# Constant setup for the node-phase bias matmuls, and the TensorE node loop that adds bias and multiplies by packed weights in two row halves

A Trainium2 kernel in raw Bass, reviewed for correctness before it was run.

## The reference

~~~python
import numpy as np
import jax
import jax.numpy as jnp
def _softmax(x, axis=-1):
    return jax.nn.softmax(x, axis=axis)
def _gelu(x):
    return jax.nn.gelu(x, approximate=True)
def _silu(x):
    return jax.nn.silu(x)
def _sigmoid(x):
    return jax.nn.sigmoid(x)
def _layernorm(x, axis=-1, eps=1e-05):
    m = jnp.mean(x, axis=axis, keepdims=True)
    v = jnp.var(x, axis=axis, keepdims=True)
    return (x - m) / jnp.sqrt(v + eps)
def _scatter_add(tgt, idx, src, axis=0):
    return tgt.at[idx].add(src)
def _segment_sum(src, seg, n):
    return jax.ops.segment_sum(src, seg, n)
kernel_name = 'mk_gnn_resnorm_d4_gnn_r64_58393f'
def setup_inputs(seed: int=0):
    np.random.seed(seed)
    _w = jnp.asarray
    def _rec_inputs():
        import jax
        import jax.numpy as jnp
        _gk = jax.random.key(seed)
        x = -0.0005121 + 1.001 * jax.random.normal(jax.random.fold_in(_gk, 1), (100000, 64), jnp.float32)
        src = jax.random.randint(jax.random.fold_in(_gk, 2), (25000,), 0, 100000, jnp.int32)
        dst = jnp.minimum((100000 * jax.random.uniform(jax.random.fold_in(_gk, 3), (25000,)) ** 2.0).astype(jnp.int32), 99999)
        _o = jnp.argsort(dst, stable=True)
        src = src[_o]
        dst = dst[_o]
        edge_attr_64 = 4.59472e-05 + 1.00006 * jax.random.normal(jax.random.fold_in(_gk, 12), (25000, 64), jnp.float32)
        return (x, src, dst, edge_attr_64)
    x, src, dst, edge_attr_64 = _rec_inputs()
    def _L0_gnn_setup():
        import jax, jax.numpy as jnp
        import numpy as np
        N_NODES = 50000
        N_EDGES = 12500
        HID = 64
        ALPHA = 0.5
        EPS = 0.1
        key = jax.random.key(seed)
        k1, k2, k3, k4 = jax.random.split(key, 4)
        h = jax.random.normal(k1, (N_NODES, HID), dtype=jnp.float32)
        gate_w = jax.random.normal(k2, (2 * HID, 1), dtype=jnp.float32) * 0.05
        gate_b = jnp.zeros((1,), dtype=jnp.float32)
        src = jax.random.randint(k3, (N_EDGES,), 0, N_NODES, dtype=jnp.int64 if jax.config.jax_enable_x64 else jnp.int32)
        dst = jax.random.randint(k4, (N_EDGES,), 0, N_NODES, dtype=jnp.int64 if jax.config.jax_enable_x64 else jnp.int32)
        return {'h': h, 'gate_w': gate_w, 'gate_b': gate_b, 'src': src, 'dst': dst}
    _L0_gnn_all = _L0_gnn_setup()
    _L0_gnn_in = {k: v for k, v in _L0_gnn_all.items() if k in ('gate_w', 'gate_b')}
    del _L0_gnn_all
    def _L1_gnn_setup():
        import jax, jax.numpy as jnp
        import numpy as np
        N_NODES = 50000
        N_EDGES = 12500
        def gat_layer(x, src, dst, W, a_s, a_d, b, concat):
            N = x.shape[0]
            H, C = a_s.shape
            h = (x @ W).reshape(N, H, C)
            alpha_s = jnp.einsum('nhc,hc->nh', h, a_s)
            alpha_d = jnp.einsum('nhc,hc->nh', h, a_d)
            logits = jax.nn.leaky_relu(alpha_s[src] + alpha_d[dst], 0.2)
            m = jax.ops.segment_max(logits, dst, num_segments=N)
            e = jnp.exp(logits - m[dst])
            s = jax.ops.segment_sum(e, dst, num_segments=N)
            a = e / s[dst]
            out = jax.ops.segment_sum(h[src] * a[:, :, None], dst, num_segments=N)
            out = out.reshape(N, H * C) if concat else out.mean(axis=1)
            return out + b
        key = jax.random.key(seed)
        ks = jax.random.split(key, 10)
        in_c, hid, heads, out_c = (64, 64, 2, 64)
        x = jax.random.normal(ks[0], (N_NODES, in_c), dtype=jnp.float32)
        edge_index = jax.random.randint(ks[1], (2, N_EDGES), 0, N_NODES, dtype=jnp.int64)
        sc = lambda f: 1.0 / np.sqrt(f)
        W1 = jax.random.normal(ks[2], (in_c, heads * hid), dtype=jnp.float32) * sc(in_c)
        as1 = jax.random.normal(ks[3], (heads, hid), dtype=jnp.float32) * sc(hid)
        ad1 = jax.random.normal(ks[4], (heads, hid), dtype=jnp.float32) * sc(hid)
        b1 = jnp.zeros((heads * hid,), dtype=jnp.float32)
        W2 = jax.random.normal(ks[5], (heads * hid, heads * out_c), dtype=jnp.float32) * sc(heads * hid)
        as2 = jax.random.normal(ks[6], (heads, out_c), dtype=jnp.float32) * sc(out_c)
        ad2 = jax.random.normal(ks[7], (heads, out_c), dtype=jnp.float32) * sc(out_c)
        b2 = jnp.zeros((out_c,), dtype=jnp.float32)
        return {'x': x, 'edge_index': edge_index, 'W1': W1, 'as1': as1, 'ad1': ad1, 'b1': b1, 'W2': W2, 'as2': as2, 'ad2': ad2, 'b2': b2}
    _L1_gnn_all = _L1_gnn_setup()
    _L1_gnn_in = {k: v for k, v in _L1_gnn_all.items() if k in ('W1', 'as1', 'ad1', 'b1', 'W2', 'as2', 'ad2', 'b2')}
    del _L1_gnn_all
    def _L2_gnn_setup():
        import jax, jax.numpy as jnp
        import numpy as np
        N_NODES = 50000
        N_EDGES = 12500
        FEAT_DIM = 64
        key = jax.random.key(seed)
        k1, k2, k3 = jax.random.split(key, 3)
        x = jax.random.normal(k1, (N_NODES, FEAT_DIM), dtype=jnp.float32)
        beta = jnp.ones((1,), dtype=jnp.float32)
        row_index = jnp.sort(jax.random.randint(k2, (N_EDGES,), 0, N_NODES, dtype=jnp.int32))
        col_index = jax.random.randint(k3, (N_EDGES,), 0, N_NODES, dtype=jnp.int32)
        return {'x': x, 'beta': beta, 'row_index': row_index, 'col_index': col_index}
    _L2_gnn_all = _L2_gnn_setup()
    _L2_gnn_in = {k: v for k, v in _L2_gnn_all.items() if k in ('beta',)}
    del _L2_gnn_all
    def _L3_gnn_setup():
        import jax, jax.numpy as jnp
        import numpy as np
        N_NODES = 100000
        N_EDGES = 1250000
        D = 64
        key = jax.random.key(seed)
        ks = jax.random.split(key, 8)
        x = jax.random.normal(ks[0], (N_NODES, D), dtype=jnp.float32)
        edge_index = jax.random.randint(ks[1], (2, N_EDGES), 0, N_NODES, dtype=jnp.int64)
        edge_attr = jax.random.normal(ks[2], (N_EDGES, D), dtype=jnp.float32)
        s = 1.0 / np.sqrt(D)
        Wl = jax.random.uniform(ks[3], (D, D), jnp.float32, -s, s)
        bl = jax.random.uniform(ks[4], (D,), jnp.float32, -s, s)
        Wn = jax.random.uniform(ks[5], (D, D), jnp.float32, -s, s)
        bn = jax.random.uniform(ks[6], (D,), jnp.float32, -s, s)
        return {'x': x, 'edge_index': edge_index, 'edge_attr': edge_attr, 'Wl': Wl, 'bl': bl, 'Wn': Wn, 'bn': bn}
    _L3_gnn_all = _L3_gnn_setup()
    _L3_gnn_in = {k: v for k, v in _L3_gnn_all.items() if k in ('Wl', 'bl', 'Wn', 'bn')}
    del _L3_gnn_all
    return {'x': x, 'src': src, 'dst': dst, 'edge_attr_64': edge_attr_64, 'L0_gnn_gate_w': _L0_gnn_in['gate_w'], 'L0_gnn_gate_b': _L0_gnn_in['gate_b'], 'L1_gnn_W1': _L1_gnn_in['W1'], 'L1_gnn_as1': _L1_gnn_in['as1'], 'L1_gnn_ad1': _L1_gnn_in['ad1'], 'L1_gnn_b1': _L1_gnn_in['b1'], 'L1_gnn_W2': _L1_gnn_in['W2'], 'L1_gnn_as2': _L1_gnn_in['as2'], 'L1_gnn_ad2': _L1_gnn_in['ad2'], 'L1_gnn_b2': _L1_gnn_in['b2'], 'L2_gnn_beta': _L2_gnn_in['beta'], 'L3_gnn_Wl': _L3_gnn_in['Wl'], 'L3_gnn_bl': _L3_gnn_in['bl'], 'L3_gnn_Wn': _L3_gnn_in['Wn'], 'L3_gnn_bn': _L3_gnn_in['bn']}
def reference(x, src, dst, edge_attr_64, L0_gnn_gate_w, L0_gnn_gate_b, L1_gnn_W1, L1_gnn_as1, L1_gnn_ad1, L1_gnn_b1, L1_gnn_W2, L1_gnn_as2, L1_gnn_ad2, L1_gnn_b2, L2_gnn_beta, L3_gnn_Wl, L3_gnn_bl, L3_gnn_Wn, L3_gnn_bn):
    import jax
    import jax.numpy as jnp
    def _L0_gnn_ref(h, gate_w, gate_b, src, dst):
        import jax, jax.numpy as jnp
        import numpy as np
        N_NODES = 50000
        N_EDGES = 12500
        HID = 64
        ALPHA = 0.5
        EPS = 0.1
        n_nodes = h.shape[0]
        n_edges = src.shape[0]
        deg = jax.ops.segment_sum(jnp.ones((n_edges,), h.dtype), dst, num_segments=n_nodes)
        norm = jnp.clip(deg, 1.0, None) ** (-0.5)
        b_node = jnp.zeros((n_nodes,), h.dtype)
        w_dst = gate_w[:h.shape[1], 0]
        w_src = gate_w[h.shape[1]:, 0]
        g = jnp.tanh(h[dst] @ w_dst + h[src] @ w_src + gate_b[0])
        e = g * (norm[dst] * norm[src] * ALPHA + (EPS - ALPHA) * b_node[dst] * b_node[src])
        z = jax.ops.segment_sum(h[src] * e[:, None], dst, num_segments=n_nodes)
        return z
    def _L1_gnn_ref(x, edge_index, W1, as1, ad1, b1, W2, as2, ad2, b2):
        import jax, jax.numpy as jnp
        import numpy as np
        N_NODES = 50000
        N_EDGES = 12500
        def gat_layer(x, src, dst, W, a_s, a_d, b, concat):
            N = x.shape[0]
            H, C = a_s.shape
            h = (x @ W).reshape(N, H, C)
            alpha_s = jnp.einsum('nhc,hc->nh', h, a_s)
            alpha_d = jnp.einsum('nhc,hc->nh', h, a_d)
            logits = jax.nn.leaky_relu(alpha_s[src] + alpha_d[dst], 0.2)
            m = jax.ops.segment_max(logits, dst, num_segments=N)
            e = jnp.exp(logits - m[dst])
            s = jax.ops.segment_sum(e, dst, num_segments=N)
            a = e / s[dst]
            out = jax.ops.segment_sum(h[src] * a[:, :, None], dst, num_segments=N)
            out = out.reshape(N, H * C) if concat else out.mean(axis=1)
            return out + b
        N = x.shape[0]
        loops = jnp.arange(N, dtype=edge_index.dtype)
        src = jnp.concatenate([edge_index[0], loops])
        dst = jnp.concatenate([edge_index[1], loops])
        h = gat_layer(x, src, dst, W1, as1, ad1, b1, concat=True)
        out = gat_layer(h, src, dst, W2, as2, ad2, b2, concat=False)
        return out
    def _L2_gnn_ref(x, beta, row_index, col_index):
        import jax, jax.numpy as jnp
        import numpy as np
        N_NODES = 50000
        N_EDGES = 12500
        FEAT_DIM = 64
        N = x.shape[0]
        eps = 1e-08
        xn = x * jax.lax.rsqrt(jnp.sum(x * x, axis=-1, keepdims=True) + eps)
        att = beta[0] * jnp.sum(xn[row_index] * xn[col_index], axis=-1)
        m = jax.ops.segment_max(att, row_index, num_segments=N)
        m = jnp.where(jnp.isfinite(m), m, 0.0)
        e = jnp.exp(att - m[row_index])
        denom = jax.ops.segment_sum(e, row_index, num_segments=N)
        alpha = e / jnp.maximum(denom[row_index], 1e-16)
        out = jax.ops.segment_sum(alpha[:, None] * x[col_index], row_index, num_segments=N)
        return out
    def _L3_gnn_ref(x, edge_index, edge_attr, Wl, bl, Wn, bn):
        import jax, jax.numpy as jnp
        import numpy as np
        N_NODES = 100000
        N_EDGES = 1250000
        D = 64
        src = edge_index[0]
        dst = edge_index[1]
        e_proj = edge_attr @ Wl + bl
        msg = jax.nn.relu(x[src] + e_proj)
        agg = jax.ops.segment_sum(msg, dst, num_segments=x.shape[0])
        return (x + agg) @ Wn + bn
    edge_index = jnp.stack([src, dst])
    x = _layernorm(x + _L0_gnn_ref(x, L0_gnn_gate_w, L0_gnn_gate_b, src, dst), axis=-1)
    x = _layernorm(x + _L1_gnn_ref(x, edge_index, L1_gnn_W1, L1_gnn_as1, L1_gnn_ad1, L1_gnn_b1, L1_gnn_W2, L1_gnn_as2, L1_gnn_ad2, L1_gnn_b2), axis=-1)
    x = _layernorm(x + _L2_gnn_ref(x, L2_gnn_beta, src, dst), axis=-1)
    x = _layernorm(x + _L3_gnn_ref(x, edge_index, edge_attr_64, L3_gnn_Wl, L3_gnn_bl, L3_gnn_Wn, L3_gnn_bn), axis=-1)
    return x
_drawn_inputs = setup_inputs
def setup_inputs(seed=0):
    import zlib
    import numpy as np
    out = dict(_drawn_inputs(seed))
    spreads = {'L1_gnn_b1': (0.0, 0.1), 'L1_gnn_b2': (0.0, 0.1)}
    factors = {'L1_gnn_ad1': 3.495, 'L1_gnn_ad2': 11.552, 'L3_gnn_bl': 5.354}
    for name, (base, spread) in spreads.items():
        noise = np.random.default_rng([zlib.crc32(name.encode()), seed]).standard_normal(out[name].shape)
        drawn = base * np.exp(spread * noise) if base else spread * noise
        out[name] = jnp.asarray(drawn.astype(out[name].dtype))
    for name, factor in factors.items():
        out[name] = (out[name] * factor).astype(out[name].dtype)
    return out
~~~

## The kernel before

This version failed with a data race:

~~~text
RaceCondition: Single-core race (core 0)
WRITE(ones_pair) without proper synchronization with prior op WRITE(ones_pair) which is DVE instruction #9, but this WRITE is only synchronized with DVE instructions through #0.
Prior Instruction I-177 : DVE Memset out=[dt.bfloat16@ones_pair_set:[[125, 128], [1, 125]]] mode=Const constant=0 
Current Instruction I-178 : DVE Memset out=[dt.bfloat16@ones_pair_set:[[125, 3], [1, 125]]] mode=Const constant=16256  update:S[s_v]++1
~~~

Parts that the change does not touch are left out, as marked.

~~~python
from contextlib import ExitStack
import concourse.bass as bass
from concourse import mybir
F32 = mybir.dt.float32
I32 = mybir.dt.int32
BF16 = mybir.dt.bfloat16
ALU = mybir.AluOpType
ACT = mybir.ActivationFunctionType
AX = mybir.AxisListType.X
NODES, EDGES, D, H = 100000, 25000, 64, 2
P = 125
NJ = NODES // P
ROWS = EDGES + NODES
J = EDGES // P
NC = 8
SPLIT = 112
ROWS_DONE = 2 * 16
PALL = 128
U = 2
EPS = 1e-5
START = (20, 40)
GROUPS = (0, 4, 9, 14, 19, 23, 25)
W1ROW, W2ROW = D + 5, 2 * D + 4
NW = W2ROW + 4 + D
SORT = 32768
LOW_BITS, SKIP_AT, SKIP, BASE, PAD_KEY = 15, 64768, 768, 256, 129600
assert EDGES <= 1 << LOW_BITS and ROWS <= PAD_KEY
FAR = 1 << 20
SCANS_BETWEEN = 2
FPS = 16
LOW = -1e38
# ... lines 32 to 55 left out
def skewed_by_two(eng, pairs_n, body):
    body(0, 0, True, False)
    for i in range(1, 4):
        body(i, i % 2, True, True)
    with eng.Fori(2, pairs_n // 2) as k:
        for q in range(2):
            body(2 * k + q, q, True, True)
    body(pairs_n, 0, False, True)
def skewed3(eng, pairs_n, body, chain=None):
    body(0, True, False, False)
    body(1, True, True, False)
    before = chain.n if chain else 0
    body(2, True, True, True)
    per = chain.n - before if chain else 0
    with eng.Fori(3, pairs_n) as i:
        if chain:
            total = chain.n
            chain.base, chain.n = (i - 3) * per + total, 0
        body(i, True, True, True)
        if chain:
            assert chain.n == per
    if chain:
        chain.base, chain.n = 0, total + (pairs_n - 3) * per
    body(pairs_n, False, True, True)
    body(pairs_n + 1, False, False, True)
def build(nc, x, src, dst, edge_attr, gate_w, gate_b, W1, as1, ad1, b1, W2, as2, ad2, b2, beta, Wl, bl, Wn, bn, out):
    ctx = ExitStack()
    with ctx:
        def sb(name, shape, dt=F32):
            return ctx.enter_context(nc.sbuf_tensor(name, shape, dt))
        def sem(name):
            return ctx.enter_context(nc.semaphore(name))
# ... lines 88 to 98 left out
        wa = sb("wa", [128, 4])
        node_w = sb("node_w", [128, NW])
        out_w = sb("out_w", [D, D])
        wn_pair = sb("wn_pair", [128, 128])
# ... lines 103 to 105 left out
        ones3 = sb("ones3", [3, 128], BF16)
        bias_parts = [sb(f"bias_parts{n}", [1, 3, w], BF16) for n, w in enumerate((D, D, NW))]
        node_bias = sb("node_bias", [128, 2 * NW], BF16)
        ones_pair = sb("ones_pair", [128, P], BF16)
        piece = sb("bias_part", [1, NW], BF16)
        rest = sb("bias_rest", [1, NW])
        wa_pair = sb("wa_pair", [128, 8])
        att1 = sb("att1", [128, 4, D])
# ... lines 114 to 116 left out
        wl_diag = sb("wl_diag", [128, 128])
        bias_row = sb("bias_row", [1, NW])
        r_x1 = [sb(f"r_x1{u}", [P, NC, W1ROW]) for u in range(U)]
        both_x_t = sb("x_t", [128, U * NC * P])
        x_t = [both_x_t[:, u * NC // 2 * P:(u + 1) * NC // 2 * P] for u in range(U)]
        row_mean = sb("row_mean", [128, 1])
        b1_col = sb("b1_col", [128, 1])
# ... lines 124 to 130 left out
        banks = ctx.enter_context(nc.psum_tensor("banks", [128, 8, 512], F32))
# ... lines 132 to 135 left out
        X1 = nc.dram_tensor("x1_rows", [ROWS, W1ROW], F32).ap()
        H2 = nc.dram_tensor("h2_rows", [ROWS, W2ROW], F32).ap()
        X2 = nc.dram_tensor("x2_rows", [ROWS, D], F32).ap()
        X3 = nc.dram_tensor("x3_rows", [ROWS, D], F32).ap()
        NORM = nc.dram_tensor("norm_rows", [NODES, 2], F32).ap()
        PLACES = nc.dram_tensor("edge_places", [2, EDGES], I32).ap()
        ED = nc.dram_tensor("x1_mixed_edge_rows", [EDGES, 2 * D], F32).ap()
        EP = nc.dram_tensor("edge_projections", [EDGES, D], F32).ap()
        SORTED = nc.dram_tensor("sorted_pairs", [2, SORT], I32).ap()
# ... lines 145 to 149 left out
        A = sb("edge_rows", [PALL, J * (W1ROW + D)])
# ... lines 151 to 184 left out
        def scatter(g, table, frm, idx, cols, done):
            for j in range(cols):
                g.indirect_dma_start(out=table, out_offset=bass.IndirectOffsetOnAxis(ap=idx[:, j:j + 1], axis=0),
                                     in_=frm[:, j, :] if len(frm.shape) == 3 else frm[:, j:j + 1], in_offset=None,
                                     bounds_check=last_row(g, table.shape[0]), oob_is_err=False).then_inc(done, 16)
        ALL = 16 * J
        s_ends, s_gx = sems("s_ends s_gx")
        s_made, s_const, s_w, s_wd, s_w1sb, s_mixp, s_pads = sems("s_made s_const s_w s_wd s_w1sb s_mixp s_pads")
        loads = [
            (w1_dup[0:D, :], W1), (w1_dup[D:128, :], W1),
            (w2_ext[:, 0:128], W2), (out_w[0:D, :], Wn),
            (att1[:, 0:2, :], as1.unsqueeze(0).to_broadcast([128, H, D])),
            (att1[:, 2:4, :], ad1.unsqueeze(0).to_broadcast([128, H, D])),
            (att2[:, 0:2, :], as2.unsqueeze(0).to_broadcast([128, H, D])),
            (att2[:, 2:4, :], ad2.unsqueeze(0).to_broadcast([128, H, D])),
            (b1_col[:, :], b1.unsqueeze(1)), (b2_row[:, :], b2.unsqueeze(0)), (bn_row[:, :], bn.unsqueeze(0)),
            (bn_all[:, :], bn.unsqueeze(0).to_broadcast([P, D])),
            (bl_row[:, :], bl.unsqueeze(0)),
            (gw[:, :, :], gate_w.rearrange("(s f) o -> o s f", s=2).to_broadcast([P, 2, D])),
            (gb[:, :], gate_b.unsqueeze(0).to_broadcast([P, 1])),
            (beta_all[:, :], beta.unsqueeze(0).to_broadcast([P, 1])),
        ]
        with nc.Block() as block:
            @block.sync
            def _(sp):
                sp.wait_ge(s_pads, 1)
                sp.dma_start(src_i[:, :], edges_of(src)).then_inc(s_ends, 16)
                sp.dma_start(dst_i[:, :], edges_of(dst)).then_inc(s_ends, 16)
                for to, frm in loads:
                    sp.dma_start(to, frm).then_inc(s_w, 16)
                sp.wait_ge(s_made, 1)
                for h in range(2):
                    half = slice(h * D, h * D + D)
                    sp.dma_start(wl_diag[half, half], Wl).then_inc(s_wd, 16)
                    sp.dma_start(wn_diag[half, half], Wn).then_inc(s_wd, 16)
                sp.wait_ge(s_made, 2)
                sp.dma_start(node_w[D:2 * D, :], node_w[0:D, :]).then_inc(s_wd, 16)
                for h in range(2):
                    for k in range(3):
                        sp.dma_start(node_bias[h * D + k:h * D + k + 1, :].rearrange("o (c f) -> o c f", f=NW),
                                     bias_parts[2][:, k].unsqueeze(1).to_broadcast([1, 2, NW])).then_inc(s_wd, 16)
                for h in range(2):
                    half = slice(h * D, h * D + D)
                    sp.dma_start(wn_pair[half, half], out_w[:, :]).then_inc(s_wd, 16)
                for to, frm, times, width in ((wn_bias, bias_parts[0], NC, D), (wl_bias, bias_parts[1], NC, D), (h2_bias, bias_parts[2], 3, W2ROW)):
                    for k in range(3):
                        sp.dma_start(to[k:k + 1, :].rearrange("o (c f) -> o c f", f=width),
                                     frm[:, k, 0:width].unsqueeze(1).to_broadcast([1, times, width])).then_inc(s_wd, 16)
                sp.wait_ge(s_wd, (4 + 1 + 6 + 2 + 9) * 16)
            @block.gpsimd
            def _(g):
                pool.link(g.memset(ident[:, :], 0.0))
                pool.link(g.affine_select(out=ident[:, :], in_=ident[:, :], compare_op=ALU.not_equal, fill=1.0,
                                          base=0, pattern=[[-1, 128]], channel_multiplier=1))
                g.memset(eps[:, :], EPS)
                g.memset(eps8[:, :], 1e-8).then_inc(s_const, 1)
                g.wait_ge(s_ends, 2 * 16)
                gather(g, xs_all, x, src_i_all, s_gx, range(START[0]))
            @block.vector
            def _(dve):
                for t in (src_i_all, dst_i_all, key_i_all, src_place_i_all):
                    done = dve.memset(t, 0)
                done.then_inc(s_pads, 1)
                for t in (scat_i_all, src_scat_i_all):
                    dve.memset(t, FAR)
                dve.memset(norm_place_all, 0.0)
                dve.memset(dst_place_i_all, 0)
                dve.memset(ones_pair[:, :], 0.0)
                for h in range(2):
                    v.link(dve.memset(ones_pair[h * D:h * D + 3, :], 1.0))
                for t in (node_bias, w1_t_diag, wl_diag, wa_pair, wn_pair):
                    dve.memset(t[:, :], 0.0)
                dve.memset(wn_diag[:, :], 0.0).then_inc(s_made, 1)
                dve.wait_ge(s_w, 16 * len(loads))
                def centre(rows, m):
                    v.link(dve.tensor_reduce(row_mean[0:rows, :], m, AX, ALU.add))
                    v.link(dve.tensor_scalar(row_mean[0:rows, :], row_mean[0:rows, :], 1.0 / D, None, ALU.mult))
                    v.link(dve.tensor_scalar(m, m, row_mean[0:rows, :], None, ALU.subtract))
                for k in range(4):
                    part = slice((k % H) * D, (k % H) * D + D)
                    v.link(dve.tensor_tensor(att_tmp[:, k, :], w1_dup[:, part], att1[:, k, :], ALU.mult))
                v.link(dve.tensor_reduce(wa[:, :], att_tmp[:, :, :], AX, ALU.add))
                for h in range(2):
                    half = slice(h * D, h * D + D)
                    dve.tensor_copy(wa_pair[half, 4 * h:4 * h + 4], wa[half, :])
                for k in range(4):
                    part = slice((k % H) * D, (k % H) * D + D)
                    v.link(dve.tensor_tensor(att_tmp[:, k, :], w2_ext[:, part], att2[:, k, :], ALU.mult))
                v.link(dve.tensor_reduce(w2_ext[:, 128:132], att_tmp[:, :, :], AX, ALU.add))
                for h in range(H):
                    centre(128, w2_ext[:, h * D:h * D + D])
                v.link(dve.tensor_tensor(w2_mean[:, :], w2_ext[:, 0:D], w2_ext[:, D:128], ALU.add))
                v.link(dve.tensor_scalar(w2_mean[:, :], w2_mean[:, :], 0.5, None, ALU.mult))
                dve.wait_ge(s_mixp, 1)
                v.link(dve.tensor_copy(w1_t[:, :], bank[0][:, 0:D]))
                for h in range(H):
                    half = slice(h * D, h * D + D)
                    done = dve.tensor_copy(w1_t_diag[half, half], w1_t[half, :])
                done.then_inc(s_w1sb, 1)
                dve.wait_ge(s_mixp, 2)
                y_cols = slice(W2ROW + 4, NW)
                v.link(dve.tensor_copy(heads_w[:, :], bank[3][:, 0:W2ROW]))
                v.link(dve.tensor_copy(node_w[0:D, 0:W2ROW], bank[1][0:D, 0:W2ROW]))
                v.link(dve.tensor_copy(node_w[0:D, W2ROW:W2ROW + 4], wa[0:D, :]))
                v.link(dve.tensor_tensor(node_w[0:D, y_cols], bank[1][0:D, W2ROW:W2ROW + D], ident[0:D, 0:D], ALU.add))
                centre(D, node_w[0:D, y_cols])
                v.link(dve.tensor_tensor(out_w[0:D, :], out_w[0:D, :], ident[0:D, 0:D], ALU.add))
                centre(D, out_w[0:D, :])
                v.link(dve.memset(bias_row[:, :], 0.0))
                v.link(dve.tensor_copy(bias_row[:, 0:W2ROW], bank[2][0:1, 0:W2ROW]))
                centre(1, b2_row[:, :])
                for cols in (slice(0, D), slice(D, 2 * D)):
                    v.link(dve.tensor_tensor(bias_row[:, cols], bias_row[:, cols], b2_row[:, :], ALU.add))
                v.link(dve.tensor_tensor(bias_row[:, y_cols], bank[2][0:1, W2ROW:W2ROW + D], b2_row[:, :], ALU.add))
                centre(1, bias_row[:, y_cols])
                centre(1, bn_row[:, :])
                v.link(dve.memset(ones3[:, :], 1.0))
                for row, to, w in ((bn_row, bias_parts[0], D), (bl_row, bias_parts[1], D), (bias_row, bias_parts[2], NW)):
                    v.link(dve.tensor_copy(rest[:, 0:w], row[:, 0:w]))
                    for k in range(3):
                        v.link(dve.tensor_copy(piece[:, 0:w], rest[:, 0:w]))
                        v.link(dve.tensor_copy(to[:, k], piece[:, 0:w]))
                        v.link(dve.tensor_tensor(rest[:, 0:w], rest[:, 0:w], piece[:, 0:w], ALU.subtract))
                for u in range(U):
                    done = dve.memset(r_x1[u][:, :, D:D + 1], 1.0)
                done.then_inc(s_made, 1)
            @block.tensor
            def _(pe):
                pe.wait_ge(s_w, 16 * len(loads))
                pe.wait_ge(s_const, 1)
                pe.transpose(bank[0][:, 0:D], w1_dup[0:D, :], ident[0:D, 0:D]).then_inc(s_mixp, 1)
                pe.wait_ge(s_w1sb, 1)
                pe.matmul(bank[3][:, 0:W2ROW], w1_t_diag[:, :], w2_ext[:, :], start=True, stop=True)
                for rows, w in ((bank[1][0:D, :], w1_t[:, :]), (bank[2][0:1, :], b1_col[:, :])):
                    pe.matmul(rows[:, 0:W2ROW], w, w2_ext[:, :], start=True, stop=True)
                    done = pe.matmul(rows[:, W2ROW:W2ROW + D], w, w2_mean[:, :], start=True, stop=True)
                done.then_inc(s_mixp, 1)
        def rowbuf(name, width, n=U):
# ... lines 323 to 336 left out
        NCH = NJ // NC
# ... lines 338 to 353 left out
        def rows_dma(sp, to, frm, done):
            for part in (slice(0, SPLIT), slice(SPLIT, P)):
                sp.dma_start(to[part, :], frm[part, :]).then_inc(done, 16)
        def node_rows(t, i, u, width):
# ... lines 358 to 362 left out
        def transposed_act(u):
            return nc.scalar.copy(x_t[u], bank[4 + u][:, 0:NC // 2 * P])
        def add_bias(pe, to, bias):
            pe.matmul(to, ones3[:, 0:P], bias, start=True, stop=False)
        sn = phase("node", "centred squares squares2 var var2 dev dev2 x1 turned turned_sb x1_rows product terms row x2", "loaded x1_out h2_out x2_out")
        product = [banks[0:P, 2 * h:2 * h + 2, 0:2 * NW].rearrange("p b (c w) -> p b c w", w=NW) for h in range(2)]
        NPAIRS = NCH // 2
        def half(t, h):
# ... lines 371 to 421 left out
                        dve.tensor_tensor(x1_in[u][:, :, 0:D], n_c[u][:, :, :], wide(n_r[u][:, :]), ALU.mult).then_inc(sn.x1, 1)
                if a:
                    for u in range(U):
                        dve.wait_ge(sn.loaded[u], ROWS_DONE * i + ROWS_DONE)
                        v.link(dve.tensor_reduce(n_mean[u][:, :], n_in[u][:, :, :], AX, ALU.add))
                        v.link(dve.tensor_scalar(n_mean[u][:, :], n_mean[u][:, :], -1.0 / D, None, ALU.mult))
                        dve.tensor_tensor(n_c[u][:, :, :], n_in[u][:, :, :], wide(n_mean[u][:, :]), ALU.add).then_inc(sn.centred, 1)
                if c:
                    for u in range(U):
                        dve.wait_ge(sn.squares2, 4 * k + 2 * u + 2)
                        dve.tensor_reduce(n_var2[u][:, :], n_out[u][:, :, :], AX, ALU.add).then_inc(sn.var2, 1)
                    for u in range(U):
                        dve.wait_ge(sn.dev2, 2 * k + u + 1)
                        v.link(dve.reciprocal(n_r2[u][:, :], n_sd2[u][:, :]))
                        if not is_at(i, 2):
                            dve.wait_ge(sn.x2_out[u], ROWS_DONE * k)
                        dve.wait_ge(sn.row, 4 * k + 2 * u + 2)
                        dve.tensor_tensor(r_x2[u][:, :, :], e_dup[u][:, :, 0, :], wide(n_r2[u][:, :]), ALU.mult).then_inc(sn.x2, 1)
            skewed3(nc.vector, NPAIRS, body, v)
        def nodes_act(act):
            def body(i, a, b, c):
                j, k = i - 1, i - 2
                if b:
                    for u in range(U):
                        act.wait_ge(sn.var, 2 * j + u + 1)
                        nc.scalar.activation(n_sd[u][:, :], n_var[u][:, :], ACT.Sqrt, bias=eps[0:P, :]).then_inc(sn.dev, 1)
                for u in range(U):
                    if c:
                        act.wait_ge(sn.x1_rows, 2 * k + u + 1)
                        for h in range(2):
                            act.wait_ge(sn.product, 4 * k + 2 * u + h + 1)
                            y = product[h][:, :, :, W2ROW + 4:NW]
                            nc.scalar.copy(half(r_x1[u][:, :, D + 1:W1ROW], h), product[h][:, :, :, W2ROW:W2ROW + 4]).then_inc(sn.terms, 1)
                            nc.scalar.activation(half(n_out[u][:, :, :], h), y, ACT.Square, scale=D ** -0.5).then_inc(sn.squares2, 1)
                            if h == 0 and not is_at(i, 2):
                                act.wait_ge(sn.x2, 2 * k - 1 + u)
                                act.wait_ge(sn.h2_out[u], ROWS_DONE * k)
                            nc.scalar.copy(half(e_dup[u][:, :, 0, :], h), y)
                            nc.scalar.copy(half(r_h2[u][:, :, :], h), product[h][:, :, :, 0:W2ROW]).then_inc(sn.row, 1)
                    if b:
                        act.wait_ge(sn.turned, 2 * j + u + 1)
                        transposed_act(u).then_inc(sn.turned_sb, 1)
                if a:
                    for u in range(U):
                        act.wait_ge(sn.centred, 2 * i + u + 1)
                        nc.scalar.activation(flat(n_sq[u][:, :, :]), flat(n_c[u][:, :, :]), ACT.Square, scale=D ** -0.5).then_inc(sn.squares, 1)
                if c:
                    for u in range(U):
                        act.wait_ge(sn.var2, 2 * k + u + 1)
                        nc.scalar.activation(n_sd2[u][:, :], n_var2[u][:, :], ACT.Sqrt, bias=eps[0:P, :]).then_inc(sn.dev2, 1)
            skewed3(nc.scalar, NPAIRS, body)
        def nodes_pe(pe):
            def body(i, a, b, c):
                j, k = i - 1, i - 2
                for u in range(U):
                    if c:
                        pe.wait_ge(sn.turned_sb, 2 * k + u + 1)
                        for h in range(2):
                            if u or not is_at(i, 2):
                                pe.wait_ge(sn.row, 4 * k - 1 + 2 * u + h)
                            for b in range(2):
                                pe.matmul(bank[2 * h + b][0:P, 0:2 * NW], ones_pair[b * D:b * D + D, :], node_bias[b * D:b * D + D, :], start=True, stop=False)
                            for n in range(2):
                                at = (2 * h + n) * P
                                for b in range(2):
                                    rows = slice(b * D, b * D + D)
                                    done = pe.matmul(product[h][:, b, n, :], x_t[u][rows, at:at + P], node_w[rows, :], start=False, stop=n == 1)
                            done.then_inc(sn.product, 1)
                    if b:
                        pe.wait_ge(sn.x1, 2 * j + u + 1)
                        transposed_rows(pe, x1_in[u], u).then_inc(sn.turned, 1)
            skewed3(nc.tensor, NPAIRS, body)
        assert ROWS // P // NC % 2
        sx3 = phase("x3", "squares var dev x3", "loaded stored")
        X3CH = ROWS // P // NC
        def x3_sp(sp):
            def load(i, u):
                rows_dma(sp, flat(r_x2[u][:, :, :]), node_rows(X2, i, u, D), sx3.loaded[u])
            def store(i, u):
                rows_dma(sp, node_rows(X3, i, u, D), flat(n_out[u][:, :, :]), sx3.stored[u])
            for u in range(U):
                load(0, u)
            with nc.sync.Fori(1, X3CH // 2) as i:
                for u in range(U):
                    sp.wait_ge(sx3.x3, 2 * i - 1 + u)
                    load(i, u)
                    store(i - 1, u)
            for u in range(U):
                sp.wait_ge(sx3.x3, X3CH - 2 + u)
                if u < X3CH % 2:
                    load(X3CH // 2, u)
                store(X3CH // 2 - 1, u)
            sp.wait_ge(sx3.x3, X3CH)
            store(X3CH // 2, 0)
        def x3_stored(eng):
            for u in range(U):
                eng.wait_ge(sx3.stored[u], ROWS_DONE * ((X3CH + 1 - u) // 2))
        def x3_dve(dve):
            def body(i, us):
                for u in us:
                    dve.wait_ge(sx3.squares, turn(i, 1, 0, u, us))
                    dve.tensor_reduce(n_var[u][:, :], n_sq[u][:, :, :], AX, ALU.add).then_inc(sx3.var, 1)
                for u in us:
                    dve.wait_ge(sx3.dev, turn(i, 1, 0, u, us))
                    v.link(dve.reciprocal(n_r[u][:, :], n_sd[u][:, :]))
                    if not is_first(i):
                        dve.wait_ge(sx3.stored[u], ROWS_DONE * i)
                    dve.tensor_tensor(n_out[u][:, :, :], r_x2[u][:, :, :], wide(n_r[u][:, :]), ALU.mult).then_inc(sx3.x3, 1)
            pairs(nc.vector, X3CH, body, v)
        def x3_act(act):
            def body(i, us):
                for u in us:
                    act.wait_ge(sx3.loaded[u], ROWS_DONE * i + ROWS_DONE)
                    nc.scalar.activation(flat(n_sq[u][:, :, :]), flat(r_x2[u][:, :, :]), ACT.Square, scale=D ** -0.5).then_inc(sx3.squares, 1)
                for u in us:
                    act.wait_ge(sx3.var, turn(i, 1, 0, u, us))
                    nc.scalar.activation(n_sd[u][:, :], n_var[u][:, :], ACT.Sqrt, bias=eps[0:P, :]).then_inc(sx3.dev, 1)
            pairs(nc.scalar, X3CH, body)
        so = phase("out", "turned turned_sb y squares copied var dev row", "loaded0 loaded1 stored0 stored1")
        so_loaded, so_stored = (so.loaded0, so.loaded1), (so.stored0, so.stored1)
        o_in, o_out = (n_c, n_in), (n_out, r_x2)
        assert NPAIRS % 2 == 0
        def out_load(sp, i, q):
            for u in range(U):
                if not is_first(i) and not is_at(i, 1):
                    sp.wait_ge(so.turned, 2 * i - 3 + u)
                rows_dma(sp, flat(o_in[q][u][:, :, :]), node_rows(X3[EDGES:ROWS], i, u, D), so_loaded[q][u])
# ... lines 549 to 563 left out
        def out_pe(pe):
            def body(i, q, a, b):
                if b:
                    for u in range(U):
# ... lines 568 to 571 left out
                        for c in range(NC // 2):
                            done = pe.matmul(y_bank(1 - q, u)[:, c * 128:(c + 1) * 128], n_t[u][:, c * P:(c + 1) * P], wn_pair[:, :],
                                             start=False, stop=c == NC // 2 - 1)
                        done.then_inc(so.y, 1)
                if a:
# ... lines 577 to 600 left out
        def out_dve(dve, start, end):
# ... lines 602 to 613 left out
            if start == 0:
                for q in range(2):
                    body(0, q, True)
            first, links = max(start // 2, 1), v.n
            with nc.vector.Fori(first, end // 2) as k:
                v.base, v.n = (k - first) * 2 * U + links, 0
                for q in range(2):
                    body(k, q, False)
            v.base, v.n = 0, links + (end // 2 - first) * 2 * U
        prev_i, next_i = plane("prev_i", I32), plane("next_i", I32)
# ... lines 624 to 641 left out
        ECH = J // NC
# ... lines 643 to 735 left out
        SW = NC + 1
# ... lines 737 to 752 left out
        SF, SLOT_BITS = SORT // 128, SORT.bit_length() - 1
        F_BITS = SF.bit_length() - 1
# ... lines 755 to 760 left out
        FULL = EDGES // SF
# ... lines 762 to 771 left out
        STEPS = list(sort_steps())
        CUTS = [0, STEPS.index(("direct", F_BITS + 1)), STEPS.index(("direct", F_BITS + 4)), len(STEPS)]
        PARTS = list(zip(CUTS, CUTS[1:]))
# ... lines 775 to 833 left out
        def sort_pe(pe, part):
            now = 0
            for what, _ in STEPS[part[0]:part[1]]:
                if what == "turn":
                    crossings["pe"] += 1
                    pe.wait_ge(s_tin, crossings["pe"])
                    for h in range(SF // 128):
                        part = slice(h * 128, h * 128 + 128)
                        ins = pe.transpose(bank[0][:, part], k_srt[now][:, part], ident[:, :])
                    ins.then_inc(s_tout, 1)
# ... lines 844 to 846 left out
        ORDER_DONE = (5 * 16, (5 + 6) * 16, (5 + 6 + 5) * 16)
# ... lines 848 to 939 left out
        def transpose_pairs(pe, frm, to):
            for c in range(NC // 2):
                done = pe.transpose(to[:, c * P:(c + 1) * P], flat(frm[:, 2 * c:2 * c + 2, :]), ident[0:P, 0:P])
            return done
        def product_pairs(pe, u, w, to, alone=True):
            for c in range(NC // 2):
                done = pe.matmul(to[0:P, c * 128:(c + 1) * 128], n_t[u][:, c * P:(c + 1) * P], w[:, :], start=alone, stop=alone or c == NC // 2 - 1)
# ... lines 947 to 981 left out
        def project_pe(pe):
            def product(i):
                u = i % 2
                pe.wait_ge(sp_.turned_sb, i + 1)
# ... lines 986 to 988 left out
                for c in range(NC // 2):
                    done = pe.matmul(bank[6 + u][0:P, c * 128:(c + 1) * 128], p_t[u][:, c * P:(c + 1) * P], wl_diag[:, :], start=False, stop=c == NC // 2 - 1)
                done.then_inc(sp_.y, 1)
            for i in range(ECH):
# ... lines 993 to 999 left out
                if i:
                    product(i - 1)
            product(ECH - 1)
        def project_act(act):
            def row(i):
# ... lines 1005 to 1029 left out
        with nc.Block() as block:
            @block.gpsimd
            def _(g):
# ... lines 1033 to 1042 left out
                g.indirect_dma_start(out=X1, out_offset=bass.IndirectOffsetOnAxis(ap=first_scat_i[:, :], axis=0), in_=first_x1, in_offset=None,
                                     bounds_check=last_row(g, ROWS), oob_is_err=False).then_inc(s_first, 16)
                g.wait_ge(s_first, 2 * 16)
            @block.sync
# ... lines 1047 to 1059 left out
            def _(dve):
# ... lines 1061 to 1079 left out
                def step(i):
                    if i < ECH:
                        c, t = slice(i * NC, i * NC + NC), ring[i % 4]
                        mean = n_mean[i % 2]
                        if i:
# ... lines 1085 to 1105 left out
                for n, (start, end) in enumerate(groups):
                    a, b = start * NC, end * NC
                    c = slice(a, b)
                    dve.wait_ge(s_got[n], got_done(n, 1))
                    dots(xd, 0, heads[0], (start, end))
# ... lines 1111 to 1143 left out
            def _(act):
# ... lines 1145 to 1174 left out
                for n, (start, end) in enumerate(groups):
                    c = slice(start * NC, end * NC)
                    act.wait_ge(s0.tanh_in, n + 1)
                    nc.scalar.activation(heads[0][:, c], heads[0][:, c], ACT.Tanh, bias=gb[:, :]).then_inc(s0.tanh, 1)
# ... lines 1179 to 1189 left out
            def _(pe):
                nodes_pe(pe)
                project_pe(pe)
                def products(i):
# ... lines 1194 to 1197 left out
                    for c in range(NC // 2):
                        done = pe.matmul(bank[2 + u][0:P, 8 * c:8 * c + 8], n_t[u][:, c * P:c * P + P], wa_pair[:, :], start=True, stop=True)
                    done.then_inc(s0.terms, 1)
                for i in range(ECH):
# ... lines 1202 to 1210 left out
                pe.wait_ge(s0.row, ECH)
                pe.matmul(bank[2][0:P, 0:8], n_t[1][:, 0:P], wa_pair[:, :], start=True, stop=True).then_inc(s0.terms, 1)
        crossings["bank"] = bank[0]
        s1 = phase("att1", "args exps repeated own x turned turned_sb h2 row", "loaded mixed stored")
        xa = rows_of(0, W1ROW)
        turned_pair = [[t[:, :] for t in n_t], [o1_t[:, b * (NC // 2 * P):(b + 1) * (NC // 2 * P)] for b in range(2)]]
        SHARE = 2 * J // 5
        GPSIMD_COLS, VECTOR_COLS = slice(0, SHARE), slice(SHARE, J)
# ... lines 1219 to 1221 left out
        GCOLS = NC * max(end - start for start, end in groups)
# ... lines 1223 to 1230 left out
        LAST = NC * (groups[-1][1] - groups[-1][0])
# ... lines 1232 to 1247 left out
        def running_softmax(dve, s, rows, at, n):
            a, b = (NC * c for c in groups[n])
            c, w = slice(a, b), b - a
            if n:
                was = NC * (groups[n - 1][1] - groups[n - 1][0])
# ... lines 1253 to 1281 left out
        def merge_own(dve, s, n, share):
            a, b = (NC * c for c in groups[n])
            c, w = slice(a, b), b - a
            dve.wait_ge(s.exps, 2 * n + 2)
            for h in range(H):
# ... lines 1287 to 1303 left out
        def sum_chunk(dve, s, i, start, rows_of_head):
            c, w = slice(i * NC, i * NC + NC), slice((i - start) * NC, (i - start) * NC + NC)
            if i:
                v.link(dve.tensor_copy(all_sums[:, :, :, 0], all_sums[:, :, :, NC]))
# ... lines 1308 to 1312 left out
        def factors_act(act, s, i, start):
            if i >= 2:
                act.wait_ge(s.x, i - 1)
            w = slice((i - start) * NC, (i - start) * NC + NC)
            repeat_act(factors[i % 2][0], run[:, 0, w])
            repeat_act(factors[i % 2][1], run[:, 1, w], s.repeated)
# ... lines 1319 to 1370 left out
        with nc.Block() as block:
            @block.gpsimd
            def _(g):
# ... lines 1374 to 1382 left out
                g.indirect_dma_start(out=H2, out_offset=bass.IndirectOffsetOnAxis(ap=first_scat_i[:, :], axis=0), in_=first_row, in_offset=None,
                                     bounds_check=last_row(g, ROWS), oob_is_err=False).then_inc(s_first, 16)
                g.wait_ge(s_first, 4 * 16)
            @block.vector
            def _(dve):
# ... lines 1388 to 1391 left out
                for n, (start, end) in enumerate(groups):
# ... lines 1393 to 1395 left out
                    for i in range(start, end):
                        u, w = i % 2, slice((i - start) * NC, (i - start) * NC + NC)
                        sum_chunk(dve, s1, i, start, both)
                        parts = (n_sq[u], n_in[u])
# ... lines 1400 to 1422 left out
            def _(pe):
# ... lines 1424 to 1433 left out
                def heads_chunk(i):
# ... lines 1435 to 1438 left out
                    for c in range(NC):
# ... lines 1440 to 1442 left out
                        done = pe.matmul(h2_slot(c), turned_pair[u][c // 4][:, c % 4 * P:c % 4 * P + P], heads_w[:, :],
                                         start=False, stop=c % 3 == 2 or c == NC - 1)
                    done.then_inc(s1.h2, 1)
                for start, end in groups:
# ... lines 1447 to 1457 left out
                add_bias(pe, bank[4][0:P, 0:W2ROW], h2_bias[:, 0:W2ROW])
                pe.matmul(bank[4][0:P, 0:W2ROW], turned_pair[0][0][:, 0:P], heads_w[:, :], start=False, stop=True).then_inc(s1.h2, 1)
            @block.scalar
            def _(act):
# ... lines 1462 to 1537 left out
        with nc.Block() as block:
            @block.gpsimd
            def _(g):
# ... lines 1541 to 1550 left out
                g.indirect_dma_start(out=X2, out_offset=bass.IndirectOffsetOnAxis(ap=first_scat_i[:, :], axis=0), in_=first_x2, in_offset=None,
                                     bounds_check=last_row(g, ROWS), oob_is_err=False).then_inc(s_first, 16)
                g.wait_ge(s_first, 8 * 16)
            @block.vector
            def _(dve):
# ... lines 1556 to 1560 left out
                def step(i, start):
                    u = i % 2
                    if i < ECH:
                        w = slice((i - start) * NC, (i - start) * NC + NC)
                        sum_chunk(dve, s2, i, start, both)
                        if i >= 2:
# ... lines 1567 to 1773 left out
        OUT_CUTS = (8, 18, 28, 38, 44, 46)
        def edges_dma(sp, to, table, n, done):
            rows = table[0:EDGES].rearrange("(p j) f -> p j f", p=P)
            cols = slice(groups[n][0] * NC, groups[n][1] * NC)
            for part in (slice(0, SPLIT), slice(SPLIT, P)):
                sp.dma_start(to[part, cols, :], rows[part, cols, :]).then_inc(done, 16)
        with nc.Block() as block:
# ... lines 1781 to 1809 left out
            def _(dve):
# ... lines 1811 to 1814 left out
                def message(n):
                    cols = slice(groups[n][0] * NC, groups[n][1] * NC)
                    dve.wait_ge(s_got[n], got_done(n, 6))
                    dve.wait_ge(s4.loaded[n % 2], ROWS_DONE * (n // 2 + 1))
# ... lines 1819 to 1871 left out
_INS = ['x', 'src', 'dst', 'edge_attr_64', 'L0_gnn_gate_w', 'L0_gnn_gate_b', 'L1_gnn_W1', 'L1_gnn_as1', 'L1_gnn_ad1', 'L1_gnn_b1', 'L1_gnn_W2', 'L1_gnn_as2', 'L1_gnn_ad2', 'L1_gnn_b2', 'L2_gnn_beta', 'L3_gnn_Wl', 'L3_gnn_bl', 'L3_gnn_Wn', 'L3_gnn_bn']
def kernel(**inputs):
# ... lines 1874 to 1876 left out
    from concourse.bass_utils import run_bass_kernel_spmd
    nc = bacc.Bacc("TRN2", target_bir_lowering=False, num_devices=1)
    arrays, args = {}, []
    for name in _INS:
        a = np.ascontiguousarray(inputs[name])
        arrays[f"in_{name}_dram"] = a
        args.append(nc.dram_tensor(f"in_{name}_dram", a.shape, mybir.dt.from_np(a.dtype), kind="ExternalInput").ap())
    out = nc.dram_tensor("out_dram", (100000, 64), mybir.dt.float32, kind="ExternalOutput").ap()
# ... lines 1885 to 1888 left out
~~~

## The change

The node phase multiplies pairs of transposed row chunks by a weight matrix held twice, once in partitions 0–63 and once in 64–127, so that each half of the array fills its own PSUM bank. A bf16 matmul first seeds each bank with the bias, held as three bf16 parts in rows 0–2 and 64–66 of `node_bias`, whose other rows are zero. The change fills `ones_pair` with 1.0 in one memset, since zero rows of `node_bias` already contribute nothing. It also names the loop over the two halves `odd`, so that it no longer shares a name with the stage flag `b`.

~~~diff
--- before.py
+++ after.py
@@ -248,11 +248,9 @@
                 for t in (scat_i_all, src_scat_i_all):
                     dve.memset(t, FAR)
                 dve.memset(norm_place_all, 0.0)
                 dve.memset(dst_place_i_all, 0)
-                dve.memset(ones_pair[:, :], 0.0)
-                for h in range(2):
-                    v.link(dve.memset(ones_pair[h * D:h * D + 3, :], 1.0))
+                dve.memset(ones_pair[:, :], 1.0)
                 for t in (node_bias, w1_t_diag, wl_diag, wa_pair, wn_pair):
                     dve.memset(t[:, :], 0.0)
                 dve.memset(wn_diag[:, :], 0.0).then_inc(s_made, 1)
                 dve.wait_ge(s_w, 16 * len(loads))
@@ -478,15 +476,15 @@
                         pe.wait_ge(sn.turned_sb, 2 * k + u + 1)
                         for h in range(2):
                             if u or not is_at(i, 2):
                                 pe.wait_ge(sn.row, 4 * k - 1 + 2 * u + h)
-                            for b in range(2):
-                                pe.matmul(bank[2 * h + b][0:P, 0:2 * NW], ones_pair[b * D:b * D + D, :], node_bias[b * D:b * D + D, :], start=True, stop=False)
+                            for odd in range(2):
+                                pe.matmul(bank[2 * h + odd][0:P, 0:2 * NW], ones_pair[odd * D:odd * D + D, :], node_bias[odd * D:odd * D + D, :], start=True, stop=False)
                             for n in range(2):
                                 at = (2 * h + n) * P
-                                for b in range(2):
-                                    rows = slice(b * D, b * D + D)
-                                    done = pe.matmul(product[h][:, b, n, :], x_t[u][rows, at:at + P], node_w[rows, :], start=False, stop=n == 1)
+                                for odd in range(2):
+                                    rows = slice(odd * D, odd * D + D)
+                                    done = pe.matmul(product[h][:, odd, n, :], x_t[u][rows, at:at + P], node_w[rows, :], start=False, stop=n == 1)
                             done.then_inc(sn.product, 1)
                     if b:
                         pe.wait_ge(sn.x1, 2 * j + u + 1)
                         transposed_rows(pe, x1_in[u], u).then_inc(sn.turned, 1)
~~~

## The check

The check is the build for the chip, then a run in the instruction-level simulator with its race detector on. The run must end, and the outputs must be finite and agree with the reference within bounds. The ways it can end:

A. it passes
B. a data race: two accesses to the same memory (SBUF, PSUM or DRAM) that nothing orders, a PSUM bank conflict among them
C. a semaphore race: a wait that different increments can meet, or an increment or clear that is not ordered with a wait and can change what the wait sees
D. deadlock or hang: instructions wait on each other for ever, whether the build finds the cycle, the simulator stops, or the run times out
E. NaN or inf turns up in an output or on the way
F. wrong values: finite, but they differ from the reference by more than the check allows
G. a read of memory that was never written or still holds another tile's data, or an access out of bounds
H. the build refuses the kernel: no space, an operand or instruction that the hardware rules do not allow, or a check of the builder such as low-precision accumulation
I. the chip stops the program with an error

## The review, before the run

**The reported race.** The old code wrote `ones_pair` with an unlinked zero memset and then wrote ones over parts of it. `v.link` orders what follows an instruction, so the first overwrite had nothing before it. Now `dve.memset(ones_pair[:, :], 1.0)` is the only write. Its only reader is `nodes_pe`, in a later `nc.Block`. Other setup constants cross that boundary the same way, for example `eps`, which GpSimd writes and ScalarE reads.

**Links removed.** Two `v.link` calls are gone. The counter `v.n` is kept by the helper, and `skewed3` takes differences of it, so no absolute count is baked in. The next memsets go to separately named tensors. The overlapping write to `wa_pair` comes after linked `att_tmp` products that follow its memset. `w1_t_diag` is likewise covered.

**Value of the bias product.** `node_bias` is zeroed over all 128 × 400 elements. SP then waits `s_made` ≥ 2 and writes rows `h * D + k` for k in 0..2. With all-ones weights, each 64-row contraction yields the sum of the three parts plus 61 zeros, the same sum as before. No row is unwritten, so no NaN can enter. SP's final count, 4 + 1 + 6 + 2 + 9 = 22 transfers, matches the loops.

**Flag shadowing.** In the old body, `for b in range(2)` left `b == 1`. The last call, `body(pairs_n + 1, False, False, True)`, would then have entered `if b:` and waited for `sn.x1` values that never come. With `odd`, `b` stays False there. Both inner loops and the `product[h][:, odd, n, :]` index are renamed, and no stale use remains in the body.

**PSUM banks.** Rows 0–63 write only bank 2h and rows 64–127 write only bank 2h + 1, for bias and product alike. This respects the rule on the Trainium skill's PSUM page that different row tiles must not write one bank and quadrant together. The bias matmul has `start=True` over columns 0:400 (2·NW, NW = 200). The two products then accumulate at 0:200 and 200:400, with stop on the second. Clearing is per bank, so the order is right. The output and projection loops also set stop only on the last slice.

**Reuse of product banks.** Use (k, u, h) must follow the ScalarE reads of the previous u. That use raises `sn.row` to 4k + 2(u−1) + h + 1 = 4k − 1 + 2u + h, exactly the wait. Only k = 0, u = 0 skips it. `done` is the last matmul of each half; the Trainium skill's TensorE page says matmuls complete in program order, so one increment covers both banks.

**x_t and banks 4/5.** ScalarE waits for both `sn.product` counts of (k, u) before `transposed_act(u)` overwrites `x_t[u]`. PE waits `sn.turned_sb` 2k + u + 1 before transposing into bank 4 + u again. Both are safe.

**ScalarE outputs.** `n_out` is rewritten only after `sn.var2`, `e_dup` after `sn.x2` reaches 2k − 1 + u, and `r_h2` after `sn.h2_out`. The counts agree, and the two halves should be disjoint chunks.

**Deadlock.** PE products need `turned_sb` from the previous body and rows already issued. PE transposes need `x1` from the same DVE body, which needs `dev` from the top of the ScalarE body. No cycle shows. With 50 pairs, the prologue, loop and two drain calls balance.

**Build.** The earlier version got past the build to the simulator with the same operand shapes.

**Least trust.** The body of `half(t, h)` is not shown. It must map (odd, n) to chunk 4h + 2n + odd; a different split would permute rows and give wrong values. The earlier run stopped at instruction 178, so it gives no evidence about any later phase.

Chances: A 0.74, B 0.07, C 0.02, D 0.05, E 0.01, F 0.07, G 0.02, H 0.01, I 0.01.

Forecast: A.

## The result

The version passed the check. It also gave the right result on a Trainium2 chip.

## Why

**The reported race is gone because there is only one write left.** The tool named two writes to `ones_pair`, the first as "DVE instruction #9". Counting the memsets in the setup vector block from one gives four over `src_i_all` to `src_place_i_all`, two of `FAR`, `norm_place_all`, `dst_place_i_all`, and then the zero memset of `ones_pair`, which is ninth. It carried no link. The next write to the same tensor did carry one (`update:S[s_v]++1`), but it was itself "only synchronized with DVE instructions through #0". A link on the second write cannot order the first. After the change `dve.memset(ones_pair[:, :], 1.0)` stands alone, and its reader, `nodes_pe`, is called in a later `nc.Block`.

**The bias sum is unchanged.** `ones_pair` used to be zero outside rows 0–2 and 64–66. Now every row is one, so the zeros of `node_bias` alone keep the other 61 rows of each half out of the sum. They come from `for t in (node_bias, w1_t_diag, wl_diag, wa_pair, wn_pair):`. SP overwrites only rows `h * D + k`, after `sp.wait_ge(s_made, 2)`. Had `node_bias` been missing from that list, the 61 rows of each half would have been unwritten memory, read by the bias matmul (not run).

**The rename removes a second fault, hidden behind the first.** In the old `nodes_pe`, `for b in range(2):` left the stage flag `b` at 1. `NJ` is 800, there are 100 chunks, and `NPAIRS` is 50. The last call, `body(pairs_n + 1, False, False, True)`, has i = 51 and j = 50. With `b` at 1 it would have entered `if b:` and waited for `sn.x1` to reach 2·50 + 0 + 1 = 101. The vector body raises `sn.x1` once for each `u` in the 50 calls with `b` set, 100 in all (its loop header is left out above; the other waits `2 * j + u + 1` ask for the same count), so TensorE would have waited for ever. That follows from the code; the old version was reported for the race, and this hang was not run. In every other call with `c` set, `b` is already true, so only the last drain call was exposed.

**PSUM groups.** The bias matmul writes columns 0:400 of bank 2h + odd with `start=True`. The two products add at 0:200 and 200:400 with `start=False`. A `start=True` on the second product would clear the bank's written-bits after the first had finished; a `start=True` on either would replace its bias (not run). Rows 0–63 write only bank 2h and rows 64–127 only bank 2h + 1, so in this loop the two row tiles never share a bank.

**Reuse of the banks.** `pe.wait_ge(sn.row, 4 * k - 1 + 2 * u + h)` is exactly the count that ScalarE reaches after its last read of the previous use: 4k + 1 + h for u = 1, 4k − 1 + h for u = 0. One count lower would let TensorE overwrite a bank before the copy into `r_h2` had finished (not run). In this phase `x_t[u]` is rewritten only after ScalarE has waited for both `sn.product` counts of that u.

**What is not settled.** The two edits were tested together, so no run shows either alone. The race report names one pair of writes and does not say what else the old version would have met. The pass shows that the check found no fault in the rest of the kernel, but does not explain why in the parts left out above, such as `half(t, h)`.

## On a chip

A simulator pass leaves open effects of real timing; the PSUM page of the Trainium skill says that a mistake in the written-bits gives wrong numbers and no error. Here the version also gave the right result on a Trainium2 chip, which is evidence for the conditions of that run only.

## The review in hindsight

The review was right. Two steps decided it. The first was seeing that a single memset leaves no write to order, together with checking that all-ones weights are harmless because `node_bias` is zeroed over all partitions. The second was the paragraph "Flag shadowing", which found that the old loop variable would have turned on `if b:` in the last drain call, and checked that no stale use of the name remains in the body. The bank-reuse count, "exactly the wait", was worked out for the general case and holds for both values of u.

One small flaw does not touch the forecast: "The earlier run stopped at instruction 178" can be taken to make the label `I-178` a position in the run, though its inference, no evidence about later phases, stands. The count that the message does give is "DVE instruction #9", which matches the ninth memset in the vector block. The doubt over `half(t, h)` was fair, since its body is left out above; the pass closes it.

## What to carry to other kernels

When a region is first cleared and then partly overwritten on one engine, check that a link sits on the first write or on an instruction between the two, as with the linked products between the memset of `wa_pair` and its later copies here, or that an explicit drain stands between them, or drop one of the writes. If one factor of a product is made constant, check that the other factor is written and zero wherever the old constant masked it. In bodies driven by stage flags, check that no inner loop reuses a flag's name, and trace the last drain calls, where the flags differ from the steady state.
